# A change to a kernel

A Trainium2 kernel in Tile. Each change is traced through the code before it is run; then its result is given, and at the end why.

## The reference

~~~python
import numpy as np
import jax
import jax.numpy as jnp
def _softmax(x, axis=-1):
    return jax.nn.softmax(x, axis=axis)
def _gelu(x):
    return jax.nn.gelu(x, approximate=True)
def _silu(x):
    return jax.nn.silu(x)
def _sigmoid(x):
    return jax.nn.sigmoid(x)
def _layernorm(x, axis=-1, eps=1e-5):
    m = jnp.mean(x, axis=axis, keepdims=True)
    v = jnp.var(x, axis=axis, keepdims=True)
    return (x - m) / jnp.sqrt(v + eps)
def _scatter_add(tgt, idx, src, axis=0):
    return tgt.at[idx].add(src)
def _segment_sum(src, seg, n):
    return jax.ops.segment_sum(src, seg, n)
kernel_name = 'mk_adj_preln_d2_adj_512_aa432c'
def setup_inputs(seed: int = 0):
    np.random.seed(seed)
    _w = jnp.asarray
    def _rec_inputs():
        import jax
        import jax.numpy as jnp
        _gk = jax.random.key(seed)
        x = -0.0003929 + 0.9999 * jax.random.normal(jax.random.fold_in(_gk, 1), (32, 512, 512), jnp.float32)
        _w = (1.0 + jnp.arange(512, dtype=jnp.float32)) ** -0.5
        _w = _w / _w.mean()
        _pij = jnp.clip(0.03125 * _w[:, None] * _w[None, :], 0.0, 1.0)
        _a = jax.random.uniform(jax.random.fold_in(_gk, 2), (32, 512, 512)) < _pij
        _a = jnp.logical_or(_a, jnp.eye(512, dtype=bool))
        _af = _a.astype(jnp.float32)
        _af = _af * jax.random.uniform(jax.random.fold_in(_gk, 3), (32, 512, 512), jnp.float32, 0.05, 1)
        adj = _af
        _nm = jnp.ones((32, 512), dtype=bool)
        nodemask = jnp.where(_nm, 1.0, 0.0).astype(jnp.float32)
        return x, adj, nodemask
    x, adj, nodemask = _rec_inputs()
    def _L0_gnn_setup():
        import jax, jax.numpy as jnp
        import numpy as np
        EPS = 1e-06
        key = jax.random.key(seed)
        k1, k2, k3 = jax.random.split(key, 3)
        B, N, F, O = (8, 4096, 512, 512)
        x = jax.random.normal(k1, (B, N, F), dtype=jnp.float32)
        adj = jax.random.uniform(k2, (B, N, N), dtype=jnp.float32)
        W = jax.random.normal(k3, (O, 2 * F), dtype=jnp.float32) * (1.0 / np.sqrt(2 * F))
        return {'x': x, 'adj': adj, 'W': W}
    _L0_gnn_all = _L0_gnn_setup()
    _L0_gnn_in = {k: v for k, v in _L0_gnn_all.items() if k in ('W', )}
    del _L0_gnn_all
    def _L1_gnn_setup():
        import jax, jax.numpy as jnp
        import numpy as np
        B, N, IN_DIM, ATT_DIM = (2, 8192, 512, 512)
        key = jax.random.key(seed)
        k1, k2, k3, k4 = jax.random.split(key, 4)
        X = jax.random.normal(k1, (B, N, IN_DIM), dtype=jnp.float32)
        adj = jax.random.uniform(k2, (B, N, N), dtype=jnp.float32)
        mask = jnp.ones((B, N), dtype=jnp.float32)
        Wqk = jax.random.normal(k3, (IN_DIM, 2 * ATT_DIM), dtype=jnp.float32) / np.sqrt(IN_DIM)
        Wv = jax.random.normal(k4, (IN_DIM, IN_DIM), dtype=jnp.float32) / np.sqrt(IN_DIM)
        return {'X': X, 'adj': adj, 'mask': mask, 'Wqk': Wqk, 'Wv': Wv}
    _L1_gnn_all = _L1_gnn_setup()
    _L1_gnn_in = {k: v for k, v in _L1_gnn_all.items() if k in ('Wqk', 'Wv', )}
    del _L1_gnn_all
    return {
        "x": x,
        "adj": adj,
        "nodemask": nodemask,
        "L0_gnn_W": _L0_gnn_in["W"],
        "L1_gnn_Wqk": _L1_gnn_in["Wqk"],
        "L1_gnn_Wv": _L1_gnn_in["Wv"],
    }
def reference(x, adj, nodemask, L0_gnn_W, L1_gnn_Wqk, L1_gnn_Wv):
    import jax
    import jax.numpy as jnp
    def _L0_gnn_ref(x, adj, W):
        import jax, jax.numpy as jnp
        import numpy as np
        EPS = 1e-06
        deg = jnp.sum(adj, axis=-1, keepdims=True)
        agg = jnp.einsum('bij,bjf->bif', adj, x) / jnp.maximum(deg, EPS)
        cat = jnp.concatenate([x, agg], axis=2)
        out = jnp.einsum('bnf,of->bno', cat, W)
        return jax.nn.relu(out)
    def _L1_gnn_ref(X, adj, mask, Wqk, Wv):
        import jax, jax.numpy as jnp
        import numpy as np
        B, N, IN_DIM, ATT_DIM = (2, 8192, 512, 512)
        qk = X @ Wqk
        q, k = jnp.split(qk, 2, axis=-1)
        v = X @ Wv
        att_dim = q.shape[-1]
        inv_scale = 1.0 / jnp.sqrt(jnp.float32(att_dim))
        k_m = k * mask[:, :, None]
        agg = jnp.einsum('bij,bjd->bid', adj, k_m)
        w = inv_scale * mask * jnp.einsum('bid,bid->bi', q, agg)
        L = jax.nn.softmax(w, axis=1)[:, :, None] * v
        return L
    h = jnp.maximum(_layernorm(x, axis=-1), 0.0)
    x = x + _L0_gnn_ref(h, adj, L0_gnn_W)
    h = jnp.maximum(_layernorm(x, axis=-1), 0.0)
    x = x + _L1_gnn_ref(h, adj, nodemask, L1_gnn_Wqk, L1_gnn_Wv)
    return x
~~~

## The kernel

This version passes the check below. Parts that the changes do not touch are left out, as marked.

~~~python
import math
from contextlib import ExitStack
import concourse.bass as bass
import concourse.tile as tile
from concourse import mybir
from concourse.bass import ts
from concourse.masks import make_identity
from concourse._compat import with_exitstack
from concourse.bass_isa import ReduceOp
F32 = mybir.dt.float32
AF = mybir.ActivationFunctionType
ALU = mybir.AluOpType
AX = mybir.AxisListType
P = 128
DEG_EPS = 1e-6
LN_EPS = 1e-5
@with_exitstack
def kernel_body(
    ctx: ExitStack,
    tc: tile.TileContext,
    x: bass.AP,
    adj: bass.AP,
# ... lines 23 to 27 left out
):
    nc = tc.nc
    B, N, F = x.shape
    C = N // P
    H = F // 2
    Q = 4
    R = 32
    assert N == F == 512 and w0.shape[0] == F and wv.shape[1] == F and B > 3
    scale = 1.0 / math.sqrt(wqk.shape[1] // 2)
    const = ctx.enter_context(tc.tile_pool(name="const", bufs=1))
    big = ctx.enter_context(tc.tile_pool(name="big", bufs=1))
    small = ctx.enter_context(tc.tile_pool(name="small", bufs=2))
    dram = ctx.enter_context(tc.tile_pool(name="dram", bufs=2, space=bass.MemoryType.DRAM))
    ps_m = ctx.enter_context(tc.tile_pool(name="ps_m", bufs=6, space=bass.MemoryType.PSUM))
    ps_r = ctx.enter_context(tc.tile_pool(name="ps_r", bufs=2, space=bass.MemoryType.PSUM))
    LEFT = {1: 0, 2: 1, 3: 2, 4: 3, 5: 4, 6: 5, 7: 6}
    RIGHT = {1: 0, 2: 2, 3: 3, 4: 1, 5: 4, 6: 5, 7: 6}
    LEFT_IN = {1: 0, 2: 2, 3: 1, 4: 3, 5: 4, 6: 5, 7: 6}
    PLACE = {2: 0, 3: 1, 4: 2, 7: 3, 1: 4, 6: 5, 5: 6}
    AT = {p: j for j, p in PLACE.items()}
    ORDER = [1, 2, 6, 5, 7, 3, 4]
    def slots(tag, bufs, name, pool=None):
        return (pool or big).tile([P, 7, 2, H], F32, tag=tag, bufs=bufs, name=name)
    def block(name):
        return big.tile([P, 2, H], F32, tag="tmp", bufs=4, name=name)
    def mm_tile(name):
        return ps_m.tile([P, 2, H], F32, tag="m", name=name)
    def seed_tile(name):
        return ps_r.tile([P, 2, H], F32, tag="r", name=name)
    def add(o, a, b, on=None):
        (on or nc.vector).tensor_tensor(o, a, b, op=ALU.add)
    def sub(o, a, b, on=None):
        (on or nc.vector).tensor_tensor(o, a, b, op=ALU.subtract)
    def copy(o, i):
        nc.scalar.activation(o, i, AF.Copy)
    def left_sums(s, on=None):
        return [
            lambda: add(s(4), s(2), s(3), on), lambda: sub(s(6), s(0), s(2), on),
            lambda: sub(s(5), s(4), s(0), on), lambda: sub(s(2), s(1), s(5), on),
        ]
    def right_sums(s, on=None):
        return [
            lambda: sub(s(4), s(1), s(0), on), lambda: sub(s(6), s(3), s(1), on),
            lambda: sub(s(5), s(3), s(4), on), lambda: sub(s(1), s(2), s(5), on),
        ]
    def of(t):
        return lambda i: t[:, i]
    def block_product(k, p, lt, rt, first):
        right = rt(k)
        for rc in range(2):
            for dk in range(2):
                nc.tensor.matmul(
                    p[:, rc, :],
                    lt[:, LEFT[k], dk, ts(rc, P)],
                    right[:, dk, :],
                    start=first and rc == 0 and dk == 0,
                    stop=True,
                    skip_group_check=True,
                )
    def product(name, terms, place, finish, seed=False):
        def m(k, p, first):
            for n, (lt, rt) in enumerate(terms):
                block_product(k, p, lt, rt, first and n == 0)
                yield
        pp = mm_tile(f"pp_{name}")
        yield from m(1, pp, True)
        if seed:
            pr = seed_tile(f"pr_{name}")
            copy(pr, pp)
            pq = mm_tile(f"pq_{name}")
            yield from m(5, pq, True)
            m5 = block(f"m5_{name}")
            copy(m5, pq)
            yield from m(6, pp, False)
            c12 = place(0, 1)
            copy(c12, pp)
            yield from m(2, pr, False)
            finish(0, 0, None, pr, None)
        else:
            c11 = place(0, 0)
            copy(c11, pp)
            pr = mm_tile(f"pr_{name}")
            yield from m(2, pr, True)
            finish(0, 0, c11, pr, c11)
            yield from m(6, pp, False)
            c12 = place(0, 1)
            copy(c12, pp)
            pq = mm_tile(f"pq_{name}")
            yield from m(5, pq, True)
            m5 = block(f"m5_{name}")
            copy(m5, pq)
        yield from m(7, pp, False)
        c22 = place(1, 1)
        copy(c22, pp)
        finish(1, 1, c22, m5, c22)
        yield from m(3, pq, False)
        finish(0, 1, c12, pq, c12)
        yield from m(4, pp, False)
        finish(1, 0, None, pp, None)
    def right(t):
        return lambda k: t[:, RIGHT[k]]
    def run(phase, n, plan):
        for i in range(n):
            if phase is not None:
                next(phase)
            for f in plan.get(i, []):
                f()
        if phase is not None:
            assert next(phase, "end") == "end"
    class Later:
        def __init__(self, tiles, c):
            self.tiles, self.c = tiles, c
        def __getitem__(self, k):
            return self.tiles[self.c][k]
    class Plan(dict):
        def at(self, n, f, *args):
            self.setdefault(n, []).append(lambda: f(*args))
    def by_rows(src):
        t = src.rearrange("(q c r) f -> q r c f", q=Q, c=C)
        return [t[q] for q in range(Q)]
    def load_rows(t, src):
        for q, rows in enumerate(by_rows(src)):
            nc.sync.dma_start(out=t[q * R:(q + 1) * R, :, :], in_=rows)
    def half_tile(name):
        return big.tile([P, 2, 512], F32, tag="n", bufs=2, name=name)
    def half_rows(t, src, h):
        for q, rows in enumerate(by_rows(src)):
            nc.sync.dma_start(out=t[q * R:(q + 1) * R, :, :], in_=rows[:, 2 * h:2 * h + 2, :])
    def exchange(src, name, t=None):
        if t is None:
            t = big.tile([P, 8, P], F32, tag="s", bufs=2, name=name)
        for q in range(Q):
            nc.sync.dma_start(out=t[q * R:(q + 1) * R, :, :], in_=src[:, :, ts(q, P)].rearrange("k r j -> r k j"))
        return t
    mhalf = const.tile([P, C], F32, name="mhalf")
    nc.vector.memset(mhalf, -0.5)
    X, AT_, DEG, W, Y, H1M, H1T, U, TV = ({} for _ in range(9))
    def xu_tile(name):
        return big.tile([P, C * 512], F32, tag="xu", bufs=2, name=name)
    def room_x(b):
        t = xu_tile(f"xu_{b}")
        X[b] = t.rearrange("p (c f) -> p c f", c=C)
        U[b] = t.rearrange("p (k i f) -> p k i f", k=4, i=2)
    def load_x(b):
        room_x(b)
        load_rows(X[b], x[b])
    def norm_tiles(name):
        k = name[0]
        mv = small.tile([P, C, 2], F32, tag=f"mv{k}", name=f"mv{name}")
        rstd = small.tile([P, C], F32, tag=f"rstd{k}", name=f"rstd{name}")
        nmr = small.tile([P, C], F32, tag=f"nmr{k}", name=f"nmr{name}")
        return mv, rstd, nmr
    def statistics(src, t, c, name):
        st = small.tile([P, 6], F32, tag="st", bufs=4, name=f"st{name}_{c}")
        nc.vector.bn_stats(st, src)
        nc.vector.bn_aggr(t[0][:, c, :], st)
    def variance(t, a=0, b=C):
        mv, rstd, nmr = t
        nc.vector.tensor_scalar(rstd[:, a:b], mv[:, a:b, 1], LN_EPS, None, op0=ALU.add)
        nc.gpsimd.tensor_tensor(rstd[:, a:b], rstd[:, a:b], mhalf[:, a:b], op=ALU.pow)
    def shift(t, a=0, b=C):
        mv, rstd, nmr = t
        nc.vector.scalar_tensor_tensor(
            nmr[:, a:b], mv[:, a:b, 0], -1.0, rstd[:, a:b], op0=ALU.mult, op1=ALU.mult
        )
    def normalize(o, i, t, c):
        nc.scalar.activation(o, i, AF.Relu, scale=t[1][:, c:c + 1], bias=t[2][:, c:c + 1])
    def scratch(tag, name):
        return dram.tile([C, P, 512], F32, tag=tag, name=name)
    def halves(d):
        return d.rearrange("(h c) (q r) j -> h (c q) r j", h=2, q=Q)
    class Turned:
        def __init__(self, tag, b):
            self.d = scratch(f"d{tag}", f"d{tag}_{b}")
            self.tag, self.b = tag, b
            self.s = {}
        def read(self, h):
            self.s[h] = exchange(halves(self.d)[h], f"s{self.tag}_{self.b}_{h}")
        def turn(self, h, dst):
            o = dst[:, 2 * h:2 * h + 2, :, :].rearrange("p a b (k r) -> p k (a b) r", r=R)
            nc.vector.transpose(o, self.s.pop(h).rearrange("p k (c r) -> p k c r", r=R))
        def turn_slot(self, h, a, slot):
            o = slot.rearrange("p (b k r) -> p k b r", b=2, r=R)
            nc.vector.transpose(o, self.s[h][:, :, ts(a, 2 * R)].rearrange("p k (c r) -> p k c r", r=R))
    class FrontH:
        def __init__(self, b):
            self.b = b
            self.to = Turned("hT", b)
            self.t = norm_tiles(f"0_{b}")
            self.n = {}
        def load(self, h, t=None):
            self.n[h] = half_tile(f"n_{self.b}_{h}") if t is None else t
            half_rows(self.n[h], x[self.b], h)
        def stats(self, c):
            statistics(self.n[c // 2][:, c % 2, :], self.t, c, f"0_{self.b}")
        def write(self, c):
            v = self.n[c // 2][:, c % 2, :]
            normalize(v, v, self.t, c)
            nc.sync.dma_start(out=self.to.d[c], in_=v)
        def turn(self, h):
            self.to.turn(h, hT)
        def sums(self, i):
            left_sums(of(hT))[i]()
    class FrontA:
        def __init__(self, b):
            self.b = b
            self.to = Turned("aT", b)
            DEG[b] = small.tile([P, C], F32, tag="deg", bufs=4, name=f"deg_{b}")
            self.rdeg = small.tile([P, C], F32, tag="rdeg", name=f"rdeg_{b}")
            self.n = {}
        def load(self, h):
            self.n[h] = half_tile(f"a_{self.b}_{h}")
            half_rows(self.n[h], adj[self.b], h)
        def sum(self, c):
            v = self.n[c // 2][:, c % 2, :]
            nc.scalar.activation(v, v, AF.Copy, accum_out=DEG[self.b][:, c:c + 1])
        def degrees(self, h):
            v = DEG[self.b][:, 2 * h:2 * h + 2]
            nc.vector.tensor_scalar(v, v, DEG_EPS, None, op0=ALU.max)
            nc.vector.reciprocal(self.rdeg[:, 2 * h:2 * h + 2], v)
        def factor(self):
            W[self.b] = small.tile([P, C], F32, tag="wd", bufs=3, name=f"wd_{self.b}")
            nc.gpsimd.tensor_tensor(W[self.b], DEG[self.b], mraw[:, :, self.b], op=ALU.mult)
        def write(self, c):
            v = self.n[c // 2][:, c % 2, :]
            nc.scalar.activation(v, v, AF.Copy, scale=self.rdeg[:, c:c + 1])
            nc.sync.dma_start(out=self.to.d[c], in_=v)
        def turn(self, h):
            if h == 0:
                AT_[self.b] = slots("aT", 1, f"aT_{self.b}")
            self.to.turn(h, AT_[self.b])
        def sums(self, i):
            left_sums(of(AT_[self.b]))[i]()
    class FrontH1:
        def __init__(self, b):
            self.b = b
            self.to = Turned("h1T", b)
            self.t = norm_tiles(f"1_{b}")
            self.x1 = dram.tile([P, 2048], F32, tag="dx1", name=f"dx1_{b}")
            self.raw = {}
        def stats(self, c):
            statistics(X[self.b][:, c, :], self.t, c, f"1_{self.b}")
        def keep(self):
            nc.sync.dma_start(out=self.x1, in_=X[self.b].rearrange("p c f -> p (c f)"))
        def rows(self, c):
            return H1M[self.b][:, 2 * (c // 2):2 * (c // 2) + 2, c % 2, :]
        def write(self, c, t=None):
            if c == 0:
                H1M[self.b] = slots("yh", 1, f"h1m_{self.b}")
            self.raw[c] = self.rows(c) if t is None else t
            normalize(self.raw[c], X[self.b][:, c, :].rearrange("p (a f) -> p a f", a=2), self.t, c)
            nc.sync.dma_start(out=self.to.d[c].rearrange("p (a f) -> p a f", a=2), in_=self.raw[c])
        def mask(self, c):
            nc.scalar.activation(self.rows(c), self.raw[c], AF.Copy, scale=mraw[:, c, self.b:self.b + 1])
        def masked_sums(self, i):
            right_sums(of(H1M[self.b]))[i]()
        def turn(self, h):
            if h == 0:
                H1T[self.b] = big.tile([P, 7, 7, P], F32, tag="h1T", bufs=1, name=f"h1T_{self.b}")
            for a in range(2):
                self.to.turn_slot(h, a, H1T[self.b][:, 2 * h + a, 0:4, :].rearrange("p i f -> p (i f)"))
        def sums(self, i):
            left_sums(lambda s: H1T[self.b][:, s, 0:4, :])[i]()
        def inner_sums(self, i):
            swap = {0: 0, 1: 2, 2: 1, 3: 3, 4: 4, 5: 5, 6: 6}
            left_sums(lambda n: H1T[self.b][:, :, swap[n], :])[i]()
    class Stream:
        def __init__(self):
            self.d = dram.tile([7, P, 2, H], F32, tag="dw1", bufs=1, name="dw1")
            self.tiles = []
            self.n = 0
        def load(self):
            k = ORDER[self.n % 7]
            t = big.tile([P, 2, H], F32, tag="w1", bufs=4, name=f"w1_{self.n}")
            nc.sync.dma_start(out=t, in_=self.d[RIGHT[k]])
            self.tiles.append((k, t))
            self.n += 1
        def take(self, k):
            want, t = self.tiles.pop(0)
            assert want == k
            return t
    def into(t):
        def finish(r, c, o, p, s):
            if s is None:
                copy(t[:, 2 * r + c, :, :], p)
            else:
                add(o, p, s)
        return (lambda r, c: t[:, 2 * r + c, :, :]), finish
    def layer0_y(b):
        y = Y[b] = slots("yh", 1, f"y_{b}")
        return product(f"y_{b}", [(hT, right(w2R))], *into(y))
    def layer0_out(b, w1):
        def place(r, c):
            return block(f"o_{b}_{r}{c}")
        def finish(r, c, o, p, s):
            dst = X[b][:, 2 * r:2 * r + 2, ts(c, H)]
            if s is not None:
                add(o, p, s)
                p = o
            nc.vector.scalar_tensor_tensor(dst, p, 0.0, dst, op0=ALU.max, op1=ALU.add)
        return product(f"o_{b}", [(hT, w1), (AT_[b], right(Y[b]))], place, finish)
    def layer1_u(b):
        return product(f"u_{b}", [(AT_[b], right(H1M[b]))], *into(U[b]), seed=b + 1 == B)
    def layer1_tv(b):
        t = TV[b] = tv
        left = H1T[b]
        def m(k, banks, first):
            for half in ((2, 1), (3, 0)):
                for n in half:
                    if first:
                        banks[n] = (seed_tile if n < 2 and k != 1 else mm_tile)(f"ptv_{b}_{k}_{n}")
                    for i, p in enumerate(range(2 * n, min(2 * n + 2, 7))):
                        j = AT[p]
                        nc.tensor.matmul(
                            banks[n][:, :, ts(i, P)],
                            left[:, LEFT[k], LEFT_IN[j], :],
                            mvR[:, RIGHT[k], RIGHT[j], :, :],
                            start=first and i == 0,
                            stop=True,
                            skip_group_check=True,
                        )
                yield half
        def part(o, n):
            first = [0, 4, 8, 10][n] + (2 if n < 2 else 3) * (o % 2)
            return t[:, o // 2, :, first:first + min(2, 7 - 2 * n), :].rearrange("p w b f -> p w (b f)")
        def parts(k, banks, first, use):
            for half in m(k, banks, first):
                yield
                for n in half:
                    use(n, banks[n][:, :, 0:P * min(2, 7 - 2 * n)])
        def keep(o):
            return lambda n, p: copy(part(o, n), p)
        def plus(o):
            return lambda n, p: add(part(o, n), p, part(o, n))
        pp, pr, pq, m5 = {}, {}, {}, {}
        def keep5(n, p):
            m5[n] = block(f"m5_tv_{b}_{n}")[:, :, 0:P * min(2, 7 - 2 * n)]
            copy(m5[n], p)
        yield from parts(1, pp, True, keep(0))
# ... lines 367 to 375 left out
        def m(k, banks, first):
            for n in range(2):
                if first:
                    banks[n] = mm_tile(f"pw_{which}_{b}_{k}_{n}").rearrange("p a f -> p (a f)")
                for i, p in enumerate(range(4 * n, min(4 * n + 4, 7))):
                    j = AT[p]
                    nc.tensor.matmul(
                        banks[n][:, ts(i, P)],
                        left[:, LEFT[k], LEFT_IN[j], :],
                        mvR[:, RIGHT[k], RIGHT[j], which, :],
                        start=first and i == 0,
                        stop=True,
                        skip_group_check=True,
                    )
                yield n
        def part(o, n):
            rows = t[:, o // 2, which]
            if n == 0:
                return rows[:, 0:8, :].rearrange("p (n c i) f -> p n c i f", n=2, c=2)[:, :, o % 2]
            return rows[:, 8 + 3 * (o % 2):11 + 3 * (o % 2), :]
        def like(n, p):
            if n == 0:
                return p.rearrange("p (n i f) -> p n i f", n=2, i=2)
            return p[:, 0:3 * P].rearrange("p (i f) -> p i f", f=P)
        def parts(k, banks, first, use):
            for n in m(k, banks, first):
                yield
                use(n, like(n, banks[n]))
        def keep(o):
            return lambda n, p: copy(part(o, n), p)
        def plus(o):
            return lambda n, p: add(part(o, n), p, part(o, n))
        pp, pr, pq, m5 = {}, {}, {}, {}
        def keep5(n, p):
            m5[n] = like(n, block(f"m5_w_{which}_{b}_{n}").rearrange("p a f -> p (a f)"))
            copy(m5[n], p)
# ... lines 412 to 418 left out
    def whole(b, which):
        lt = H1T[b][:, :, 0:4, :].rearrange("p s (d r) f -> p s d (r f)", d=2)
        def rt(k):
            return mvR[:, RIGHT[k], 0:4, which, :].rearrange("p (d e) f -> p d e f", d=2)
        return lt, rt
    def layer1_t(b):
        t = TV[b] = tv
        def rows(r, c):
            return t[:, r, 0, 0:8, :].rearrange("p (a i) f -> p a i f", a=2)[:, :, 2 * c:2 * c + 2, :]
        def finish(r, c, o, p, s):
            p = p.rearrange("p a (i f) -> p a i f", i=2)
            if s is None:
                copy(rows(r, c), p)
            else:
                add(rows(r, c), p, s.rearrange("p a (i f) -> p a i f", i=2))
        return product(f"t_{b}", [whole(b, 0)], lambda r, c: rows(r, c).rearrange("p a i f -> p a (i f)"), finish, seed=True)
    def layer1_v(b, post):
        lt, rt = whole(b, 1)
        pp = mm_tile(f"pp_v_{b}")
# ... lines 438 to 441 left out
        pq = mm_tile(f"pq_v_{b}")
        block_product(5, pq, lt, rt, True)
        yield
        m5 = block(f"m5_v_{b}")
# ... lines 446 to 448 left out
        c12 = block(f"c12_v_{b}")
# ... lines 450 to 468 left out
    class Post:
        def __init__(self, b, f1):
            self.b, self.f1 = b, f1
            self.acc = small.tile([P, C], F32, tag="acc", name=f"acc_{b}")
            self.w = small.tile([P, C], F32, tag="w", name=f"w_{b}")
            self.e = small.tile([P, C], F32, tag="e", name=f"e_{b}")
            self.sm = small.tile([P, C], F32, tag="sm", name=f"sm_{b}")
            for n in ("top", "gtop", "ntop", "es", "gs", "rs"):
                setattr(self, n, small.tile([P, 1], F32, tag=n, name=f"{n}_{b}"))
            self.n = {}
        def recombine(self, i, rows, which, on=None):
            def s(j):
                p = PLACE[j]
                first, step = (4 + p, 3) if p >= 4 else (4 * (p // 2) + p % 2, 2)
                t = TV[self.b][:, :, which, first:first + step + 1:step, :]
                return t if rows is None else t[:, rows]
            o, x1, x2 = [(2, 1, 2), (1, 1, 6), (5, 1, 5), (3, 5, 3), (6, 1, 7), (7, 5, 7), (4, 6, 4)][i]
            add(s(o), s(x1), s(x2), on)
        def row(self, c, which):
            return TV[self.b][:, c // 2, which, 4 * (c % 2):4 * (c % 2) + 4, :].rearrange("p i f -> p (i f)")
        def dot(self, c):
            v = self.row(c, 0).rearrange("p (a f) -> p a f", a=2)
            u = U[self.b][:, 2 * (c // 2):2 * (c // 2) + 2, c % 2, :]
            nc.vector.scalar_tensor_tensor(
                v, v, 1.0, u, op0=ALU.mult, op1=ALU.mult, accum_out=self.acc[:, c:c + 1]
            )
        def scores(self):
            nc.vector.tensor_tensor(self.w, self.acc, W[self.b], op=ALU.mult)
            nc.vector.tensor_reduce(self.top, self.w, AX.X, ALU.max)
        def maximum(self):
            nc.gpsimd.partition_all_reduce(self.gtop, self.top, channels=P, reduce_op=ReduceOp.max)
        def shift(self):
            nc.vector.tensor_scalar(self.ntop, self.gtop, -1.0, None, op0=ALU.mult)
        def exponents(self):
            nc.scalar.activation(self.e, self.w, AF.Exp, bias=self.ntop)
        def row_sum(self):
            nc.vector.tensor_reduce(self.es, self.e, AX.X, ALU.add)
            nc.gpsimd.partition_all_reduce(self.gs, self.es, channels=P, reduce_op=ReduceOp.add)
        def weights(self):
            nc.vector.reciprocal(self.rs, self.gs)
            nc.vector.tensor_scalar(self.sm, self.e, self.rs, None, op0=ALU.mult)
        def apply(self, c):
            v = self.row(c, 1)
            nc.scalar.activation(v, v, AF.Copy, scale=self.sm[:, c:c + 1])
        def half(self, h):
            return TV[self.b][:, h, 1, 0:8, :].rearrange("p i f -> p (i f)")
        def add_x1(self, h):
            nc.gpsimd.dma_start(out=self.half(h), in_=self.f1.x1[:, ts(h, 1024)], accum_op=ALU.add)
        def load_x1(self):
            self.o = xu_tile(f"out_{self.b}").rearrange("p (c f) -> p c f", c=C)
            nc.sync.dma_start(out=self.o.rearrange("p c f -> p (c f)"), in_=self.f1.x1)
        def plus(self, r, c, v):
            for a in range(2):
                o = self.o[:, 2 * r + a, ts(c, H)]
                nc.vector.scalar_tensor_tensor(
                    o, v[:, a, :], self.sm[:, 2 * r + a:2 * r + a + 1], o, op0=ALU.mult, op1=ALU.add
                )
        def store_block(self, r, c):
            for q, dst in enumerate(by_rows(out[self.b])):
                (nc.scalar if q % 2 else nc.sync).dma_start(
                    out=dst[:, 2 * r:2 * r + 2, ts(c, H)], in_=self.o[q * R:(q + 1) * R, 2 * r:2 * r + 2, ts(c, H)]
                )
        def store(self, h):
            v = self.half(h).rearrange("p (c f) -> p c f", c=2)
            for q, dst in enumerate(by_rows(out[self.b])):
                nc.sync.dma_start(out=dst[:, 2 * h:2 * h + 2, :], in_=v[q * R:(q + 1) * R])
    wide = const.tile([P, 14, 2, H], F32, name="wide")
    w2R, hT = wide[:, 0:7], wide[:, 7:14]
    tv = const.tile([P, 2, 2, 14, P], F32, name="tv")
    def weight_source(src):
        return src.rearrange("(k r) j -> k r j", r=R)
    def turn_right(t, h, k, dst):
        nc.vector.transpose(
            dst[:, 2 * k + h, :, :].rearrange("p b (k r) -> p k b r", r=R),
            t[:, :, ts(k, 2 * R)].rearrange("p k (c r) -> p k c r", r=R),
        )
    def turn_rows(t, h, dst, ordered):
        t = t.rearrange("p k (a r) -> p k a r", r=R)
        if ordered:
            for q in range(2):
                o = dst.rearrange("p a (c q r) -> p q c a r", c=C, q=Q)[:, 2 * h + q]
                nc.vector.transpose(o, t[:, q * 4:(q + 1) * 4, :, :])
        else:
            nc.vector.transpose(dst[:, :, ts(h, H)].rearrange("p a (k r) -> p k a r", r=R), t)
    mraw = const.tile([P, C, B], F32, name="mraw")
    def in_order(t):
        return t.rearrange("p (c q r) -> p q c r", c=C, q=Q)
    def natural(t):
        return t.rearrange("p (q c r) -> p q c r", c=C, q=Q)
    held = {}
    def turn_chunk(src, c, name):
        p = held[name, c] = mm_tile(f"{name}_{c}").rearrange("p a f -> p (a f)")
        for k in range(C):
            nc.tensor.transpose(p[:, ts(k, P)], src[:, ts(k, P)], held["identity"])
    def keep_chunk(dst, c, name, by=copy):
        by(
            dst[:, 2 * (c // 2):2 * (c // 2) + 2, :, ts(c % 2, P)],
            held.pop((name, c)).rearrange("p (a b i) -> p a b i", a=2, b=2),
        )
    FH, FA, F1 = {}, {}, {}
    stream = Stream()
    mv_shape = [P, 7, 7, 2, P]
    def mv_tile(name):
        return big.tile(mv_shape, F32, tag="mv", bufs=1, name=name)
    def chain(p, f, n):
        def write(c):
            f.write(c, block(f"h1_{f.b}_{c}"))
        p.at(n(2), f.keep)
        p.at(n(0), f.stats, 2)
        p.at(n(0), shift, f.t, 0, 2)
        p.at(n(0), write, 0)
        p.at(n(1), f.stats, 3)
        p.at(n(1), variance, f.t, 2, 4)
        p.at(n(1), write, 1)
        p.at(n(2), shift, f.t, 2, 4)
        p.at(n(2), f.mask, 0)
        p.at(n(2), f.mask, 1)
        p.at(n(3), write, 2)
        p.at(n(4), write, 3)
        p.at(n(4), f.mask, 2)
        p.at(n(5), f.masked_sums, 0)
        p.at(n(5), f.mask, 3)
    def start():
        late = big.tile([P, 7, 7, P], F32, tag="h1T", bufs=1, name="late").rearrange("p s i f -> p (s i f)")
        identity = held["identity"] = late[:, 5120:5248]
        make_identity(nc, identity)
        still = late[:, 5248:5248 + 512]
        nc.vector.memset(still, 0.0)
        room_x(0)
        s2 = []
        for h in range(2):
            half_rows(X[0][:, 2 * h:2 * h + 2, :], x[0], h)
            s2.append(exchange(weight_source(w0[:, F:2 * F])[8 * h:8 * h + 8], f"sw2_{h}"))
        fa = FA[0] = FrontA(0)
        fa.load(0)
        fa.load(1)
        room = mv_tile("room").rearrange("p s i a f -> p (s i a f)")
        def rows16(n):
            return room[:, n:n + 2048].rearrange("p (k f) -> p k f", f=P)
        w1R = room[:, 0:3584].rearrange("p (s b f) -> p s b f", s=7, b=2)
        s1 = exchange(weight_source(w0[:, 0:F]), "sw1", rows16(3584))
        fh = FH[1] = FrontH(1)
        for h in range(2):
            fh.load(h, room[:, 9728 + 1024 * h:9728 + 1024 * (h + 1)].rearrange("p (c f) -> p c f", c=2))
        sq = exchange(weight_source(wqk[:, 0:F]), "swq", rows16(5632))
        sk = exchange(weight_source(wqk[:, F:2 * F]), "swk", rows16(7680))
        wqT = late[:, 0:2048].rearrange("p (c f) -> p c f", c=C)
        wkT = late[:, 2048:4096].rearrange("p (c f) -> p c f", c=C)
        mask_sb, mask_by = late[:B, 4096:4608], late[:B, 4608:5120]
        nc.sync.dma_start(out=mask_sb, in_=nodemask)
        wvN = xu_tile("wvN").rearrange("p (c f) -> p c f", c=C)
        load_rows(wvN, wv)
        spare = mm_tile("spare").rearrange("p a f -> p (a f)")
        for n in range(9):
            nc.tensor.matmul(spare, still[:, 0:P], still, start=True, stop=True)
        t = norm_tiles("0_0")
        h0 = hT
        def chunk(c):
            return block(f"h_{c}").rearrange("p a f -> p (a f)")
        v = {}
        def normal(c):
            v[c] = chunk(c)
            nc.scalar.activation(
                in_order(v[c]), natural(X[0][:, c, :]), AF.Relu, scale=t[1][:, c:c + 1], bias=t[2][:, c:c + 1]
            )
        statistics(X[0][:, 0, :], t, 0, "0_0")
        statistics(X[0][:, 1, :], t, 1, "0_0")
        variance(t, 0, 2)
        for k in range(2):
            turn_right(s2[0], 0, k, w2R)
        shift(t, 0, 2)
        for c in range(2):
            normal(c)
            turn_chunk(v[c], c, "h")
        statistics(X[0][:, 2, :], t, 2, "0_0")
        statistics(X[0][:, 3, :], t, 3, "0_0")
        variance(t, 2, 4)
        keep_chunk(h0, 0, "h")
        keep_chunk(h0, 1, "h", nc.vector.tensor_copy)
        shift(t, 2, 4)
        for k in range(2):
            turn_right(s2[1], 1, k, w2R)
        r2, l0 = right_sums(of(w2R)), left_sums(of(h0))
        a0 = AT_[0] = slots("aT", 1, "aT_0")
        rows = {}
        def scale_a(c):
            rows[c] = block(f"a_{c}").rearrange("p a f -> p (a f)")
            nc.scalar.activation(
                in_order(rows[c]), natural(fa.n[c // 2][:, c % 2, :]), AF.Copy, scale=fa.rdeg[:, c:c + 1]
            )
        p = Plan()
        p.at(0, normal, 2)
        p.at(0, normal, 3)
        p.at(0, r2[0])
        p.at(0, r2[2])
        for c in range(2, 4):
            p.at(0, turn_chunk, Later(v, c), c, "h")
            p.at(0, keep_chunk, h0, c, "h", copy if c == 2 else nc.vector.tensor_copy)
        p.at(0, l0[0])
        p.at(0, l0[2])
        for f in (r2[1], l0[1], r2[3], l0[3]):
            p.at(1, f)
        p.at(1, fa.sum, 0)
        p.at(1, fa.sum, 1)
        p.at(2, fa.degrees, 0)
        p.at(2, fa.sum, 2)
        p.at(2, fa.sum, 3)
        p.at(3, fa.degrees, 1)
        r1 = right_sums(of(w1R))
        for h in range(2):
            for k in range(2):
                p.at(4 + h, turn_right, s1[:, 8 * h:8 * h + 8], h, k, w1R)
                p.at(6, r1[2 * h + k])
        p.at(3, scale_a, 0)
        p.at(3, scale_a, 1)
        p.at(4, scale_a, 2)
        p.at(4, turn_chunk, Later(rows, 0), 0, "a")
        p.at(5, keep_chunk, a0, 0, "a")
        p.at(5, turn_chunk, Later(rows, 1), 1, "a")
        p.at(5, scale_a, 3)
        p.at(6, keep_chunk, a0, 1, "a")
        p.at(6, turn_chunk, Later(rows, 2), 2, "a")
        run(layer0_y(0), 7, p)
        for f in right_sums(of(Y[0])):
            f()
        fb = FA[1] = FrontA(1)
        p = Plan()
        p.at(0, keep_chunk, a0, 2, "a")
        p.at(0, turn_chunk, Later(rows, 3), 3, "a")
        p.at(1, keep_chunk, a0, 3, "a")
        p.at(1, fb.load, 0)
        p.at(2, fb.load, 1)
        la = left_sums(of(a0))
        for k in range(4):
            p.at(2 + k // 2, la[k])
        for c in range(C):
            p.at(3 + c, fh.stats, c)
            p.at(7 + c, fh.write, c)
        p.at(6, variance, fh.t)
        p[7].insert(0, lambda: shift(fh.t))
        p.at(7, lambda: nc.sync.dma_start(out=stream.d.rearrange("s p b f -> p s (b f)"), in_=w1R.rearrange("p s b f -> p s (b f)")))
        for c in range(C):
            p.at([9, 10, 12, 13][c], fb.sum, c)
        p.at(11, fb.degrees, 0)
        p.at(12, fb.write, 0)
        p.at(13, fb.write, 1)
        p.at(7, turn_rows, sq[:, 0:8], 0, wqT, True)
        p.at(8, turn_rows, sq[:, 8:16], 1, wqT, True)
        p.at(9, turn_rows, sk[:, 0:8], 0, wkT, False)
        p.at(10, turn_rows, sk[:, 8:16], 1, wkT, False)
        p.at(10, fh.to.read, 0)
        p.at(11, fh.to.read, 1)
        def mask_order():
            nc.vector.tensor_copy(in_order(mask_by), natural(mask_sb))
        def mask_turn():
            m = held["pmk"] = mm_tile("pmk").rearrange("p a f -> p (a f)")[:, 0:C * B].rearrange("p (c b) -> p c b", c=C)
            for c in range(C):
                nc.tensor.transpose(m[:, c, :], mask_by[:, ts(c, P)], identity[:B, :B])
        def mask_keep():
            copy(mraw, held["pmk"])
        p.at(8, mask_order)
        f = F1[0] = FrontH1(0)
        p.at(12, f.stats, 0)
        p.at(12, f.stats, 1)
        p.at(13, variance, f.t, 0, 2)
        run(layer0_out(0, right(w1R)), 14, p)
        mv = mv_tile("mv")
        p = Plan()
        def multiply(d):
            m = held["m", d] = mm_tile(f"pm_{d}")
            for a in range(C):
                nc.tensor.matmul(
                    m.rearrange("p a f -> p (a f)"), wqT[:, a, ts(d, P)], wkT[:, a, :],
                    start=(a == 0), stop=(a == C - 1),
                )
        def place(d, which, src):
            nc.scalar.activation(
                mv[:, 2 * (d // 2):2 * (d // 2) + 2, 2 * (d % 2):2 * (d % 2) + 2, which, :],
                src.rearrange("p (a b f) -> p a b f", a=2, b=2), AF.Copy, scale=1.0 if which else scale,
            )
        def outer(s):
            return mv[:, s, 0:4, :, :].rearrange("p i a f -> p (i a f)")
        def inner(s):
            return mv[:, :, s, :, :].rearrange("p s a f -> p s (a f)")
        p.at(2, mask_turn)
        p.at(4, mask_keep)
        for d in range(C):
            p.at(3 * d, multiply, d)
            p.at(3 * d + 3, lambda d=d: place(d, 0, held["m", d].rearrange("p a f -> p (a f)")))
        chain(p, f, lambda k: 2 * k)
        p.at(1, fh.turn, 0)
        p.at(1, fb.degrees, 1)
        p.at(5, fh.turn, 1)
        for k in range(4):
            p.at(6 + k, fh.sums, k)
        for k in range(3):
            p.at(13, f.masked_sums, k + 1)
        p.at(12, f.to.read, 0)
        p.at(13, f.to.read, 1)
        FH[2] = FrontH(2)
        p.at(13, FH[2].load, 0)
        run(None, 14, p)
        values = [lambda d=d: place(d, 1, wvN[:, d, :]) for d in range(C)]
        return [right_sums(outer)[k] for k in range(4)] + [right_sums(inner)[k] for k in range(4)], mv, values
    engines = {
        mybir.EngineType.PE, mybir.EngineType.Activation, mybir.EngineType.DVE, mybir.EngineType.SP,
        mybir.EngineType.Pool,
    }
    with tc.manual_schedule(engines=engines):
        weights, mvR, values = start()
        post = None
        for i in range(B):
# ... lines 781 to 784 left out
            if i > 0:
                p = Plan()
                for n in range(3):
                    p.at(2 * n + 1, stream.load)
                right_y = right_sums(of(Y[i]))
                p.at(0, right_y[0])
                p.at(0, right_y[2])
                for k in (1, 3):
                    p.at(2 + 2 * (k // 2), FA[i].sums, k)
                    p.at(2 + 2 * (k // 2), right_y[k])
                if i == 1:
                    fa = FA[2]
                    for h in range(2):
                        for c in range(2):
                            p.at([2, 3, 6, 7][2 * h + c], fa.sum, 2 * h + c)
                            p.at(8 + 2 * h + c, fa.write, 2 * h + c)
                        p.at([5, 8][h], fa.degrees, h)
                    for k, g in enumerate(weights[6:]):
                        p.at(5 + 2 * k, g)
                    FH[3] = FrontH(3)
                    p.at(12, FH[3].load, 0)
                    p.at(13, FH[3].load, 1)
                f1 = F1[i - 1]
                for k in range(4):
                    p.at(k // 2, f1.sums, k)
# ... lines 810 to 818 left out
                if 1 < i and i + 2 < B:
                    fh = FH[i + 2]
                    late = i == 2
                    if late:
                        p.at(3, fh.load, 0)
                        p.at(5, fh.load, 1)
                    for c in range(C):
                        p.at((6 if late else 3) + c, fh.stats, c)
                        p.at([11, 12, 13, 13][c] if late else 10 + c, fh.write, c)
                    p.at(9 if late else 7, variance, fh.t)
                    p.at(10 if late else 9, shift, fh.t)
                if more:
                    th = FH[i + 1]
                    p.at(6 if i == 2 else 4, th.to.read, 1)
                    p.at(11, th.turn, 0)
                if 1 < i and i + 2 < B:
                    fa = FA[i + 2] = FrontA(i + 2)
                    p.at(12, fa.load, 0)
                p.at(12, f.stats, 0)
                p.at(12, f.stats, 1)
                p.at(13, variance, f.t, 0, 2)
                run(layer0_out(i, stream.take), 14, p)
                post = Post(i - 1, F1[i - 1])
                p = Plan()
                p.at(0, f.stats, 2)
                p.at(0, shift, f.t, 0, 2)
                p.at(0, f.stats, 3)
                p.at(1, variance, f.t, 2, 4)
                if last:
                    p.at(1, FA[i].factor)
                p.at(3, shift, f.t, 2, 4)
                for c in range(C):
                    p.at([2, 3, 5, 6][c], f.write, c)
                    p.at(8 + c, f.mask, c)
                p.at(1, f.keep)
                for k in range(4):
                    p.at([10, 12, 12, 12][k], f.masked_sums, k)
                if 1 < i and i + 2 < B:
                    p.at(1, fa.load, 1)
                    for h in range(2):
                        for c in range(2):
                            p.at(4 + 4 * h + 2 * c, fa.sum, 2 * h + c)
                        p.at(8 + 4 * h, fa.degrees, h)
                if i == 1:
                    fa = FA[3] = FrontA(3)
                    p.at(11, fa.load, 0)
                    p.at(13, fa.load, 1)
                    fh = FH[3]
                    for c in range(C):
                        p.at(4 + c, fh.stats, c)
                        p.at(9 + c, fh.write, c)
                    p.at(7, variance, fh.t)
                    p[9].insert(0, lambda t=fh.t: shift(t))
                if more:
                    p.at(3, th.turn, 1)
                    for k in range(4):
                        p.at(5 + k // 2, th.sums, k)
                p.at(8, f.to.read, 0)
                p.at(9, f.to.read, 1)
                if not last:
                    for k in range(7):
# ... lines 880 to 901 left out
            if i == 0:
                fh = FH[2]
                p[0].insert(0, lambda: FA[1].write(2))
                p[0].insert(1, lambda: FA[1].write(3))
                p.at(1, fh.load, 1)
                for k in range(4):
                    p.at([5, 5, 5, 6][k], weights[k])
                for c in range(C):
                    p.at(3 + c, fh.stats, c)
                p.at(6, variance, fh.t)
                for d in range(C):
                    p.at(1 + d, values[d])
            elif more:
# ... lines 915 to 920 left out
                if i == 1:
                    for c in range(C):
                        p.at(3 + c, fa.sum, c)
                    p.at(5, fa.degrees, 0)
                elif i + 2 < B:
                    for c in range(C):
                        p.at(c, fa.write, c)
                if 1 < i and i + 3 < B:
                    FH[i + 3] = FrontH(i + 3)
                    p.at(6, FH[i + 3].load, 0)
            else:
                p.at(0, f.turn, 0)
                p.at(1, post.shift)
# ... lines 934 to 937 left out
                for k in range(4):
                    p.at(2 + k // 2, f.sums, k)
                p.at(3, lambda: add(mvR[:, :, 1], mvR[:, :, 4], mvR[:, :, 0]))
                for k in range(4):
                    p.at(5 + k // 2, post.recombine, k, None, 1)
            run(layer1_u(i), 7, p)
            if more:
                p = Plan()
                fb = FA[i + 1]
                p.at(2, fb.turn, 0)
                p.at(3, fb.turn, 1)
                p.at(4, fb.sums, 0)
                p.at(4, fb.sums, 2)
                p.at(1, load_x, i + 1)
                if i + 2 < B:
                    p.at(5, FH[i + 2].to.read, 0)
                if i > 0:
                    p.at(0, post.shift)
                    p.at(1, post.exponents)
                    p.at(2, post.row_sum)
                    p.at(4, post.weights)
                    for k in range(7):
                        p.at(3 + k // 2, post.recombine, k, None, 1)
                p.at(2, FA[i].factor)
                if i == 0:
                    p.at(0, shift, fh.t)
                    for c in range(C):
                        p.at([4, 4, 5, 6][c], fh.write, c)
                    for k in range(2):
                        p.at(5 + k, weights[4 + k])
                    FA[2] = FrontA(2)
                    p.at(6, FA[2].load, 0)
                    p.at(6, FA[2].load, 1)
                elif i == 1:
                    p.at(0, fa.degrees, 1)
                    for c in range(C):
                        p.at(2 + c, fa.write, c)
                    FH[4] = FrontH(4)
                elif i + 3 < B:
                    p.at(0, FH[i + 3].load, 1)
                run(layer0_y(i + 1), 7, p)
        final = Post(B - 1, F1[B - 1])
        p = Plan()
        for k in range(4, 7):
            p.at(k - 3, post.recombine, k, None, 1)
        final.load_x1()
        for c in range(C):
            p.at(2 + c, post.apply, c)
        p.at(3, post.add_x1, 0)
        p.at(5, post.add_x1, 1)
        p.at(6, final.dot, 0)
        p.at(6, final.dot, 1)
        run(layer1_t(B - 1), 7, p)
# ... lines 991 to 1002 left out
_INS = ['x', 'adj', 'nodemask', 'L0_gnn_W', 'L1_gnn_Wqk', 'L1_gnn_Wv']
_OUTS = [((32, 512, 512), 'float32')]
def kernel(**inputs):
# ... lines 1006 to 1009 left out
    from concourse.bass_utils import run_bass_kernel_spmd as _run
    nc = _bacc.Bacc("TRN2", target_bir_lowering=False, num_devices=1)
    arrays, args = {}, []
    for name in _INS:
        a = _np.ascontiguousarray(inputs[name])
        arrays[f"in_{name}_dram"] = a
        args.append(nc.dram_tensor(f"in_{name}_dram", a.shape, _mybir.dt.from_np(a.dtype), kind="ExternalInput").ap())
    for i, (shape, dtype) in enumerate(_OUTS):
        dt = _mybir.dt.from_np(_np.dtype(dtype))
        args.append(nc.dram_tensor(f"out_{i}_dram", shape, dt, kind="ExternalOutput").ap())
# ... lines 1020 to 1025 left out
~~~

## The check

Each version is built for the chip and then run in the instruction-level simulator with its race detector on. The run must end, and the outputs must be finite and agree with the reference within bounds. A version can fail by a data race, a semaphore race, a deadlock, NaN or inf, wrong values, a read of memory that it has not written, or a refusal by the build. The simulator fills memory that was never written with NaN and refuses most reads of bytes that still belong to an earlier tile. Tile gives a tile its slot at its first write; tiles of one tag take their slots in the order in which the code first writes them, while other ready work may be reordered; a deadlock over slots is found when the kernel is built. The race detector takes semaphore waits and drains, with what follows from them, as order. Queue order serves between TensorE's matmuls and transposes, except in the row-tile case below; on another engine it does not order a compute instruction's write after an earlier compute instruction's read, whatever the distance. It also counts as data races, when nothing orders them, two engines on one PSUM bank and 32-partition quadrant, reads included; two matmuls from different row tiles of one tiling mode into one bank and quadrant; and two Pool instructions in which different Q7 cores both read or both write the same 16 partitions, the cores being counted from each operand's start partition. A wait on an engine's compute instruction covers its earlier compute instructions. Most reads of SBUF or PSUM bytes last written under another tensor's name are refused, padding included.

## Change 1, to the kernel above

~~~diff
--- before.py
+++ after.py
@@ -84,7 +84,7 @@
                     stop=True,
                     skip_group_check=True,
                 )
-    def product(name, terms, place, finish, seed=False):
+    def product(name, terms, place, finish, seed=False, sooner=False):
         def m(k, p, first):
             for n, (lt, rt) in enumerate(terms):
                 block_product(k, p, lt, rt, first and n == 0)
@@ -109,13 +109,16 @@
             pr = mm_tile(f"pr_{name}")
             yield from m(2, pr, True)
             finish(0, 0, c11, pr, c11)
-            yield from m(6, pp, False)
-            c12 = place(0, 1)
-            copy(c12, pp)
-            pq = mm_tile(f"pq_{name}")
-            yield from m(5, pq, True)
-            m5 = block(f"m5_{name}")
-            copy(m5, pq)
+            for k in (5, 6) if sooner else (6, 5):
+                if k == 6:
+                    yield from m(6, pp, False)
+                    c12 = place(0, 1)
+                    copy(c12, pp)
+                else:
+                    pq = mm_tile(f"pq_{name}")
+                    yield from m(5, pq, True)
+                    m5 = block(f"m5_{name}")
+                    copy(m5, pq)
         yield from m(7, pp, False)
         c22 = place(1, 1)
         copy(c22, pp)
@@ -185,6 +188,15 @@
         mv, rstd, nmr = t
         nc.vector.tensor_scalar(rstd[:, a:b], mv[:, a:b, 1], LN_EPS, None, op0=ALU.add)
         nc.gpsimd.tensor_tensor(rstd[:, a:b], rstd[:, a:b], mhalf[:, a:b], op=ALU.pow)
+    def first_variance(t):
+        mv, rstd, nmr = t
+        v, y, r = [small.tile([P, 2], F32, tag=n, name=n) for n in ("first_v", "first_y", "first_r")]
+        nc.vector.tensor_scalar(v, mv[:, 0:2, 1], LN_EPS, None, op0=ALU.add)
+        nc.scalar.activation(y, v, AF.Sqrt)
+        nc.vector.reciprocal(y, y)
+        nc.vector.scalar_tensor_tensor(r, y, -0.5, y, op0=ALU.mult, op1=ALU.mult)
+        nc.vector.tensor_tensor(r, r, v, op=ALU.mult)
+        nc.vector.scalar_tensor_tensor(rstd[:, 0:2], r, 1.5, y, op0=ALU.add, op1=ALU.mult)
     def shift(t, a=0, b=C):
         mv, rstd, nmr = t
         nc.vector.scalar_tensor_tensor(
@@ -315,7 +327,7 @@
         return (lambda r, c: t[:, 2 * r + c, :, :]), finish
     def layer0_y(b):
         y = Y[b] = slots("yh", 1, f"y_{b}")
-        return product(f"y_{b}", [(hT, right(w2R))], *into(y))
+        return product(f"y_{b}", [(hT, right(w2R))], *into(y), sooner=b == 0)
     def layer0_out(b, w1):
         def place(r, c):
             return block(f"o_{b}_{r}{c}")
@@ -598,6 +610,7 @@
         s2 = []
         for h in range(2):
             half_rows(X[0][:, 2 * h:2 * h + 2, :], x[0], h)
+        for h in range(2):
             s2.append(exchange(weight_source(w0[:, F:2 * F])[8 * h:8 * h + 8], f"sw2_{h}"))
         fa = FA[0] = FrontA(0)
         fa.load(0)
@@ -618,8 +631,9 @@
         nc.sync.dma_start(out=mask_sb, in_=nodemask)
         wvN = xu_tile("wvN").rearrange("p (c f) -> p c f", c=C)
         load_rows(wvN, wv)
+        nc.scalar.activation(still[:, 0:1], still[:, 1:2], AF.Sqrt)
         spare = mm_tile("spare").rearrange("p a f -> p (a f)")
-        for n in range(9):
+        for n in range(7):
             nc.tensor.matmul(spare, still[:, 0:P], still, start=True, stop=True)
         t = norm_tiles("0_0")
         h0 = hT
@@ -633,19 +647,19 @@
             )
         statistics(X[0][:, 0, :], t, 0, "0_0")
         statistics(X[0][:, 1, :], t, 1, "0_0")
-        variance(t, 0, 2)
-        for k in range(2):
-            turn_right(s2[0], 0, k, w2R)
+        first_variance(t)
         shift(t, 0, 2)
         for c in range(2):
             normal(c)
             turn_chunk(v[c], c, "h")
+        for c in range(2):
+            keep_chunk(h0, c, "h")
         statistics(X[0][:, 2, :], t, 2, "0_0")
         statistics(X[0][:, 3, :], t, 3, "0_0")
         variance(t, 2, 4)
-        keep_chunk(h0, 0, "h")
-        keep_chunk(h0, 1, "h", nc.vector.tensor_copy)
+        turn_right(s2[0], 0, 0, w2R)
         shift(t, 2, 4)
+        turn_right(s2[0], 0, 1, w2R)
         for k in range(2):
             turn_right(s2[1], 1, k, w2R)
         r2, l0 = right_sums(of(w2R)), left_sums(of(h0))
@@ -660,11 +674,11 @@
         p.at(0, normal, 2)
         p.at(0, normal, 3)
         p.at(0, r2[0])
-        p.at(0, r2[2])
         for c in range(2, 4):
             p.at(0, turn_chunk, Later(v, c), c, "h")
             p.at(0, keep_chunk, h0, c, "h", copy if c == 2 else nc.vector.tensor_copy)
         p.at(0, l0[0])
+        p.at(0, r2[2])
         p.at(0, l0[2])
         for f in (r2[1], l0[1], r2[3], l0[3]):
             p.at(1, f)
@@ -708,9 +722,9 @@
         p[7].insert(0, lambda: shift(fh.t))
         p.at(7, lambda: nc.sync.dma_start(out=stream.d.rearrange("s p b f -> p s (b f)"), in_=w1R.rearrange("p s b f -> p s (b f)")))
         for c in range(C):
-            p.at([9, 10, 12, 13][c], fb.sum, c)
-        p.at(11, fb.degrees, 0)
-        p.at(12, fb.write, 0)
+            p.at(10 + c, fb.sum, c)
+        p.at(12, fb.degrees, 0)
+        p.at(13, fb.write, 0)
         p.at(13, fb.write, 1)
         p.at(7, turn_rows, sq[:, 0:8], 0, wqT, True)
         p.at(8, turn_rows, sq[:, 8:16], 1, wqT, True)
@@ -794,6 +808,7 @@
                     p.at(2 + 2 * (k // 2), right_y[k])
                 if i == 1:
                     fa = FA[2]
+                    p.at(3, fa.load, 1)
                     for h in range(2):
                         for c in range(2):
                             p.at([2, 3, 6, 7][2 * h + c], fa.sum, 2 * h + c)
@@ -829,7 +844,7 @@
                     p.at(10 if late else 9, shift, fh.t)
                 if more:
                     th = FH[i + 1]
-                    p.at(6 if i == 2 else 4, th.to.read, 1)
+                    p.at(6 if i < 3 else 4, th.to.read, 1)
                     p.at(11, th.turn, 0)
                 if 1 < i and i + 2 < B:
                     fa = FA[i + 2] = FrontA(i + 2)
@@ -949,8 +964,6 @@
                 p.at(4, fb.sums, 0)
                 p.at(4, fb.sums, 2)
                 p.at(1, load_x, i + 1)
-                if i + 2 < B:
-                    p.at(5, FH[i + 2].to.read, 0)
                 if i > 0:
                     p.at(0, post.shift)
                     p.at(1, post.exponents)
@@ -962,12 +975,11 @@
                 if i == 0:
                     p.at(0, shift, fh.t)
                     for c in range(C):
-                        p.at([4, 4, 5, 6][c], fh.write, c)
+                        p.at(5 + c // 2, fh.write, c)
                     for k in range(2):
                         p.at(5 + k, weights[4 + k])
                     FA[2] = FrontA(2)
                     p.at(6, FA[2].load, 0)
-                    p.at(6, FA[2].load, 1)
                 elif i == 1:
                     p.at(0, fa.degrees, 1)
                     for c in range(C):
@@ -975,6 +987,8 @@
                     FH[4] = FrontH(4)
                 elif i + 3 < B:
                     p.at(0, FH[i + 3].load, 1)
+                if i + 2 < B:
+                    p.at(5 if i else 6, FH[i + 2].to.read, 0)
                 run(layer0_y(i + 1), 7, p)
         final = Post(B - 1, F1[B - 1])
         p = Plan()
~~~

### Trace

1. The hunks in diff order.
   - `product` gains `sooner`, which swaps products 6 and 5 in the unseeded branch (PSUM tag "m", SBUF tag "tmp").
   - `first_variance` is new: three `small` tags of [P, 2], 2 bufs each.
   - `layer0_y` passes `sooner=b == 0`.
   - The x[0] loads precede both `sw2` exchanges (tag "s").
   - A `Sqrt` on `still` is added, and `spare` gets 7 matmuls instead of 9.
   - `keep_chunk` 0 and 1 move up, both on ScalarE. `turn_right` calls move down, and `r2[2]` moves.
   - `fb.sum`, `degrees` and `write` move inside the plan of `layer0_out(0)`.
   - `FA[2].load(1)` moves from the y plan of i=0 to step 3 of the i=1 plan (tag "n").
   - `FH[2].to.read(1)` moves 4→6 for i=1, and `FH[2].to.read(0)` moves 5→6 for i=0 (tag "s").
   - The `FH[2]` writes move to 5,5,6,6.

2. Swapped products: are the operands ready? `run` calls `next(phase)` and then the plan's entries. Product 1 is issued at 0, product 2 at 1, product 5 at 2, product 6 at 3, product 7 at 4. Product 5 reads `LEFT[5]`=4 and `RIGHT[5]`=4. Slot 4 is written by `l0[0]` and `r2[0]` in plan 0. Product 6 reads left 5 and right 5, from `l0[2]` and `r2[2]`, also plan 0. Product 7 reads slot 6, from plan 1. Product 2 reads left 1 and right 2, which plan 0 leaves alone; `r2[3]` overwrites right 1 and `l0[3]` left 2 only in plan 1, after it. Later products 3 and 4 want those new values.

3. Does the swap change the sums? `pp` collects 1, then 6 (copied to `c12`), then 7 (copied to `c22`), then 4. `pq` starts with 5 (copied to `m5`) and adds 3 later. They are separate PSUM tiles, each with `start` only on its first matmul, so clearing the written bits of one bank leaves the other bank alone. `c12`, `pq` and `m5` are all bound before use. The algebra is unchanged.

4. Slots of "tmp" (4 bufs). The new first-write order is h_0, h_1, h_2, h_3, m5, a_0, a_1, a_2, a_3. `m5` is written at the `next` of i=3, and needs h_0 back; its last reader is the transpose of `turn_chunk` 0, issued before the run. a_0, a_1 (plan 3) and a_2 (plan 4) can use h_1, h_2, h_3, read by transposes no later than plan 0. a_3 comes in plan 5. `m5` is last read in `finish(1, 1, ...)` at the `next` of i=5, and a_0 is read by `turn_chunk` in plan 4. Either release is issued before a_3, so no cycle forms.

5. Slots of "m" (6 bufs): spare, h_0, h_1, pp, h_2, h_3, then pr takes the slot of spare, and pq now at i=2 takes that of h_0, released by `keep_chunk` 0 before the run. The next is chunk a_0 in plan 4, when h_1, h_2 and h_3 have been kept. This is not a deadlock.

6. `first_variance`. v = var + 1e-5, y = 1/sqrt(v). r = (y·−0.5)·y, then r·v, giving −0.5·v·y². The last line gives (r+1.5)·y, one Newton step for the inverse root. It writes `rstd[:, 0:2]` before `shift(t, 0, 2)` and `normal` 0 and 1 read it. Columns 2 and 3 come from `variance(t, 2, 4)` before `normal(2)`. The inputs `mv[:, 0:2]` are aggregated by the two preceding `statistics`. v is positive, so nothing non-finite appears. The Trainium skill's ScalarE page gives Sqrt a loose budget but measures 58 ULP on [1,2), and the Newton step removes most of such an error. All operands are in SBUF with equal partitions. The chain VectorE→ScalarE→VectorE is one way.

7. Does it fit? Big pool in bytes per partition: tmp 8192, aT 14336, yh 14336, n 8192, s 8192, xu 16384, h1T 25088, mv 50176, w1 8192, together 153088. Const: wide 28672, tv 28672, mraw 512, mhalf 32 padded, together 57888. Sum 210976. Small at 32 B a slot: the mv, rstd and nmr tags 384, st 128, deg 128, rdeg 64, wd 96, the four score tiles 256, the six [P,1] tags 384, together 1440. That makes 212416. The new tags add 3·2·32 = 192, giving 212608 against about 212,800. It fits by about 200 bytes, as far as the printed tiles go; some bodies are left out.

8. `still`: the memset writes all 512 columns first. The Sqrt reads column 1 (zero) and writes column 0, inside the same tile `late`. sqrt(0) is 0 and the spare result is read by nobody. The warm matmuls follow it through a tracked dependency.

9. Moved start code. `keep_chunk` 0 and 1 run after both `turn_chunk` calls, so `held` has the keys. They write h0 slots 0 and 1. `turn_right(s2[0], 0, k)` writes w2R slots 0 and 2, `s2[1]` slots 1 and 3, all before `layer0_y(0)` starts. `r2[2]` (s5 = s3−s4) still follows `r2[0]`. The two "s" tiles keep their order sw2_0, sw2_1.

10. `fb` in the 14-step plan: sums at 10, 11, 12, 13; `degrees(0)` at 12 after sums 0 and 1; writes 0 and 1 at 13 after it. `degrees(1)` stays at step 1 of the next plan, after sum 3. Writes 2 and 3 still follow. `FH[2].load(0)` at step 13 of the next plan reuses the "n" slot of a_1_0, whose last DMA is write 1.

11. Tag "n" at i=0 and i=1. `FH[2]` writes 0, 1 at step 5 and 2, 3 at step 6. `FA[2].load(0)` at 6 is appended after them and reuses n_2_0. `FA[2].load(1)` at step 3 of i=1 reuses n_2_1, whose last use is the DMA of write 3, issued earlier on the same SP queue. `fa.sum(2)` is at 6, after the load. `FH[3].load(0)` and `load(1)` at 12 and 13 follow the writes at 8–11. Does the read of a_2_1 ever precede its load? No: sums 0 and 1 touch only a_2_0.

12. Tag "s" and the DRAM scratch. `FH[2].to.read(0)` at step 6 covers chunks 0 and 1, written at 5. `read(1)` at step 6 of i=1 covers chunks 2 and 3. `th.turn(0)` is at 11 and `th.turn(1)` in the next plan at 3, both after their reads. The aT_1 turns at steps 2 and 3 free "s" slots before step 6. Lines 810–818 are left out, so another "s" read there cannot be placed; i=2 already used step 6.

13. Forecast: no certain fault is met. The riskiest new accesses are the `rstd[:, 0:2]` chain, closed by `first_variance(t)` standing before `shift(t, 0, 2)`, and the relocated `FA[2].load(1)`, closed by its step 3 before the sum at 6. The residual doubt is the small space margin and the unseen lines. The version is expected to pass.

Verdict before the run: it passes the check (chance of passing: 86 in 100).

### Result

The version passed the check. It also gave the right result on a Trainium2 chip.

## Why change 1 passed

A near version produced NaN or inf:

~~~text
NonfiniteError: dhT_2_480 has 32768 nan elements, 100%
~~~

From that version to this one:

~~~diff
--- before.py
+++ after.py
@@ -965,6 +965,4 @@
                 p.at(4, fb.sums, 2)
                 p.at(1, load_x, i + 1)
-                if i + 2 < B:
-                    p.at(5, FH[i + 2].to.read, 0)
                 if i > 0:
                     p.at(0, post.shift)
@@ -990,4 +988,6 @@
                 elif i + 3 < B:
                     p.at(0, FH[i + 3].load, 1)
+                if i + 2 < B:
+                    p.at(5 if i else 6, FH[i + 2].to.read, 0)
                 run(layer0_y(i + 1), 7, p)
         final = Post(B - 1, F1[B - 1])
~~~

The easiest place to break is the DRAM scratch `dhT_2` while i is 0. The change delays its writes: `p.at(5 + c // 2, fh.write, c)` puts chunks 0 and 1 at step 5 and chunks 2 and 3 at step 6. `FH[2].to.read(0)` reads chunks 0 and 1. `Plan.at` appends to a list, and `run` issues each step's list in the order of the list; both facts come from the code.

In the near version, `p.at(5, FH[i + 2].to.read, 0)` was registered above the `fh.write` lines. At step 5 the exchange therefore came first in the program, reading a scratch nobody had written, so no dependency on a write existed to wait for. The message fits: one DMA of `exchange` moves 8 · 32 · 128 = 32768 elements, all NaN.

The passing version registers the read after the writes, and `p.at(5 if i else 6, ...)` places it one step later for i = 0. By the code, either half alone would put the read after writes 0 and 1 (not run). For i = 1 and later, step 5 is safe: the writes of `FH[i + 2]` stand in earlier plans, for i = 1 in the plan built after `run(layer0_out(i, stream.take), 14, p)` and from i = 2 in the `layer0_out` plan. Before the change, writes 0 and 1 stood at step 4, which protected the same read line at step 5.

The trace in hindsight. Step 12 decided it: "`FH[2].to.read(0)` at step 6 covers chunks 0 and 1, written at 5". That is the relation the near version broke. The step did not mention registration order inside one step, and step 13 ranked the `rstd` chain and `FA[2].load(1)` as riskiest instead of this read. The space sum recounts to 212608 of about 212,800 bytes over the printed tiles. The pass settles the doubts about space and about the tag "s" reads near the left-out lines 810–818, on which step 12 could not conclude. The chip run also gave the right result.

To carry over. When a change delays writes in a step plan, check every read of the same DRAM scratch against them by step number, and within one step by the order of the entries in that step's list.
